# A change to a kernel

A Trainium2 kernel in raw Bass. Each change is traced through the code before it is run; then its result is given, and at the end why.

## The inputs

From the reference program:

~~~python
kernel_name = 'mk_cond_seq_d4_seqx_r8_7e983a'
~~~

The reference program's inputs, by name, type and shape:

~~~text
x: float32 [32, 32, 128]
itok_B_0_15: int32 [32]
itok_B_34_63: int32 [32]
fside_Bx16xSxS_0: float32 [32, 16, 32, 32]
itok_B_0_7: int32 [32]
condB_gatescore: float32 [32]
mask_Bx1xSxS_bk0: bool [32, 1, 32, 32]
L0_cond_down_W: float32 [32, 128]
L0_cond_down_b: float32 [32]
L0_cond_up_W: float32 [128, 32]
L0_cond_up_b: float32 [128]
L0_cond_expert_W: float32 [16, 32, 32]
L0_cond_expert_b: float32 [16, 32]
L0_cond_domain_emb: float32 [16, 32]
L0_cond_ln_gamma: float32 [128]
L0_cond_ln_beta: float32 [128]
L1_cond_W_ada: float32 [128, 256]
L1_cond_b_ada: float32 [256]
L1_cond_Wq: float32 [128, 128]
L1_cond_bq: float32 [128]
L1_cond_Wk: float32 [128, 128]
L1_cond_bk: float32 [128]
L1_cond_Wv: float32 [128, 128]
L1_cond_bv: float32 [128]
L1_cond_Wo: float32 [128, 128]
L1_cond_bo: float32 [128]
L1_cond_W1: float32 [128, 512]
L1_cond_b1: float32 [512]
L1_cond_W2: float32 [512, 128]
L1_cond_b2: float32 [128]
L1_cond_g2: float32 [128]
L1_cond_beta2: float32 [128]
L2_cond_Wi: float32 [8, 128, 512]
L2_cond_bi: float32 [8, 512]
L2_cond_Wo: float32 [8, 512, 128]
L2_cond_bo: float32 [8, 128]
L2_cond_gamma: float32 [8, 128]
L2_cond_beta: float32 [8, 128]
L3_cond_Wq: float32 [128, 128]
L3_cond_bq: float32 [128]
L3_cond_Wk: float32 [128, 128]
L3_cond_bk: float32 [128]
L3_cond_Wv: float32 [128, 128]
L3_cond_bv: float32 [128]
L3_cond_Wo: float32 [128, 128]
L3_cond_bo: float32 [128]
L3_cond_W1: float32 [128, 512]
L3_cond_b1: float32 [512]
L3_cond_W2: float32 [512, 128]
L3_cond_b2: float32 [128]
L3_cond_gamma1: float32 [128]
L3_cond_beta1: float32 [128]
L3_cond_gamma2: float32 [128]
L3_cond_beta2: float32 [128]
~~~

## The kernel

This version passes the check below. Parts that the changes do not touch are left out, as marked.

~~~python
import math
from contextlib import ExitStack
import concourse.bass as bass
from concourse import mybir
F32 = mybir.dt.float32
I32 = mybir.dt.int32
U8 = mybir.dt.uint8
ALU = mybir.AluOpType
ACT = mybir.ActivationFunctionType
AX = mybir.AxisListType
P = 128
B, S, D = 32, 32, 128
NB = P // S
NT = B // NB
H, DH = 16, 8
HG = 4
H4 = H // HG
A = 32
E0, E2 = 16, 8
FF = 512
C = FF // P
VW = H4 * DH + H4
SLOTS = 4
EPS = 1e-5
EPS2 = 1e-12
NEG = -1e30
TWO_PI = 2 * math.pi
PI_A = 6.28125
PI_B = 0.00193500518798828125
PI_C = TWO_PI - PI_A - PI_B
ROUND = 1.5 * 2.0**23
COLS = [
# ... lines 33 to 37 left out
COL = {}
_at = 0
for _n, _w in COLS:
    COL[_n] = (_at, _w)
    _at += _w
NCOL = _at
(C_DOWN_B, C_FREQ, C_PHASE, C_IOTA, C_BV1, C_G2, C_BETA2, C_BV3, C_G31, C_B31, C_G32, C_B32) = range(12)
C_B1_1, C_B1_3 = 12, 16
ROWS = ["g0", "be0", "bqkv1", "bk1", "bv1", "bo1", "b21", "bqkv3", "bk3", "bv3", "bo3", "b23"]
ROW = {n: i * D for i, n in enumerate(ROWS)}
NROW = len(ROWS) * D
STEPS = """
ada    sp   100/2300 -    ;
fs     sp   100/2500 -    ;
wl     sp   1500/8000 -   ;
down   pe   300  -    ;
gelu0  act  300  gelu ; down
expert pe   424  -    ; gelu0
# ... lines 56 to 68 left out
xbo1   pool 417  -    ; aff_b
mask1  pool 1100 -    ; fs
qkv1   pe   750  -    ; ev_b
qkvb1  dve  470  -    ; qkv1
vw1    sp   100/2300 - ; qkvb1
vr1    sp   100/2500 - ; vw1
qkt1   dve  335  -    ; qkvb1
qbd1   pool 1001 -    ; qkt1
kex1   dve  602  -    ; qkt1
# ... lines 78 to 99 left out
fo1    pe   1050 -    ; act1
res2   dve  202  -    ; fo1 xb21
tr_d   pe   134  -    ; res2
ev_d   act  158  -    ; tr_d
xbo2   pool 417  -    ; res2 wl
e1     pe   1200 -    ; ev_d wl
eve1   act  478  -    ; e1
et     pe   481  -    ; eve1
eb     dve  602  -    ; et
# ... lines 109 to 119 left out
ev_f   act  344  -    ; tr_f
xbo3   pool 417  -    ; aff_e
qkv3   pe   750  -    ; ev_f
qkvb3  dve  470  -    ; qkv3
vw3    sp   100/2300 - ; qkvb3
vr3    sp   100/2500 - ; vw3
qkt3   dve  335  -    ; qkvb3
qbd3   pool 1001 -    ; qkt3
kex3   dve  602  -    ; qkt3
# ... lines 129 to 150 left out
fo3    pe   1050 -    ; act3
res5   dve  202  -    ; fo3 xb23
gate   dve  263  -    ; res5
store  sp   100/2000 - ; gate
"""
STEP = {}
for _line in STEPS.strip().splitlines():
# ... lines 158 to 160 left out
    STEP[_name] = (_engine, _ns[0], _ns[-1] if len(_ns) > 1 else 0, _table, _deps.split())
DRAIN = {"down": "gelu0", "expert": "ebias", "up": "res0", "tr_b": "ev_b", "qkv1": "qkvb1", "sc1": "sb1",
# ... lines 163 to 166 left out
SLOT_USES = {
    "adav": [("ada", ["aff_b"])],
    "fm": [("fs", ["sb1"])],
    "wexp": [("wl", ["e2", "aff_e"])],
    "qkv": [("qkvb1", ["qkt1", "vw1"]), ("qkvb3", ["qkt3", "vw3"])],
    "vdram": [("vw1", ["vr1"]), ("vw3", ["vr3"])],
    "qkt": [("qkt1", ["qbd1", "kex1"]), ("qkt3", ["qbd3", "kex3"])],
    "qbd": [("qbd1", ["sc1"]), ("qbd3", ["sc3"])],
# ... lines 175 to 180 left out
    "cxt": [("evct1", ["wo1"]), ("evct3", ["wo3"])],
    "hg": [("act1", ["fo1"]), ("eb", ["e2"]), ("act3", ["fo3"])],
}
TRANSFERS = {"ada": 1, "fs": 1, "wl": 2 * NB, "vw1": 1, "vr1": H4, "vw3": 1, "vr3": H4}
BANKS = 8
SIGNAL = 60
TABLE_NS = 1300
TABLE_BIAS = 15000
TILE_NS = 2000
START_NS = 14000
def plan():
    succ = {n: [] for n in STEP}
    for n, (_, _, _, _, deps) in STEP.items():
        for d in deps:
            succ[d].append(n)
    tail = {}
    for n in reversed(list(STEP)):
        _, ns, land, _, _ = STEP[n]
        tail[n] = ns + land + SIGNAL + max([tail[m] for m in succ[n]], default=0)
    starts, ends = {}, {}
    for buf, uses in SLOT_USES.items():
        for writer, readers in uses:
            starts.setdefault(writer, []).append((buf, readers))
    rank = {(n, t): tail[n] - TILE_NS * t for n in STEP for t in range(NT)}
    end = {}
    owner = {}
    bank_of, previous, order = {}, {}, []
    left = {e: [(n, t) for n in STEP for t in range(NT) if STEP[n][0] == e] for e in
            ("pe", "dve", "act", "pool", "sp")}
    free = {e: START_NS for e in left}
    free["sp"] = 0
    table = None
    held_until = [0] * BANKS
    def freed(what):
        if what not in owner:
            return 0
        readers, t = owner[what]
        times = [end.get((r, t)) for r in readers]
        return None if None in times else max(times)
    while any(left.values()):
        best = None
        for e, steps in left.items():
            for n, t in steps:
                _, ns, land, tab, deps = STEP[n]
                at = free[e]
                times = [end.get((d, t)) for d in deps]
                if None in times:
                    continue
                at = max([at] + [x + SIGNAL for x in times])
                slots = [freed((buf, t % SLOTS)) for buf, _ in starts.get(n, [])]
                if None in slots:
                    continue
                at = max([at] + [x + SIGNAL for x in slots])
                bank = None
                if n in DRAIN:
                    others = [end.get((d, t)) for d in STEP[DRAIN[n]][4] if d != n]
                    if None in others:
                        continue
                    banks = [(freed(i), i) for i in range(BANKS)]
                    banks = [(x, i) for x, i in banks if x is not None]
                    if not banks:
                        continue
                    x, bank = min(banks)
                    at = max(at, x + SIGNAL)
                cost = ns
                score = at - rank[n, t] * 1e-3
                switch = e == "act" and tab != "-" and tab != table
                if switch:
                    cost += TABLE_NS
                key = (at + (TABLE_BIAS if switch else 0), -rank[n, t])
                if best is None or True:
                    cand = (e, n, t, at, cost, bank, switch)
                    best = best or []
                    best.append(cand)
        by_engine = {}
        for c in best:
            by_engine.setdefault(c[0], []).append(c)
        choice = None
        for e, cs in by_engine.items():
            first = min(c[3] for c in cs)
            ready = [c for c in cs if c[3] <= first + WINDOW.get(e, 0)]
            pick = max(ready, key=lambda c: rank[c[1], c[2]] - (TABLE_BIAS if c[6] else 0) - (c[3] - first))
            if choice is None or pick[3] < choice[3]:
                choice = pick
        e, n, t, at, cost, bank, switch = choice
        _, ns, land, tab, deps = STEP[n]
        left[e].remove((n, t))
        order.append((n, e, t))
        if e == "act" and tab != "-":
            table = tab
        free[e] = at + cost
        end[n, t] = at + cost + land
        before = []
        for buf, readers in starts.get(n, []):
            before.append(owner.get((buf, t % SLOTS), ([], 0)))
            owner[buf, t % SLOTS] = (readers, t)
        if bank is not None:
            before.append(owner.get(bank, ([], 0)))
            owner[bank] = ([DRAIN[n]], t)
            bank_of[n, t] = bank
        previous[n, t] = [(r, bt) for readers, bt in before for r in readers]
    return order, bank_of, previous, max(end.values())
WINDOW = {"act": 1500}
ORDER, BANK_OF, PREVIOUS, PLANNED_NS = plan()
def build(nc, a, out):
    ctx = ExitStack()
    with ctx:
        def sb(name, shape, dt=F32):
            return ctx.enter_context(nc.sbuf_tensor(name, shape, dt))
        def sem(name):
            return ctx.enter_context(nc.semaphore(name))
        vdram = a["vdram"]
        bank = [ctx.enter_context(nc.psum_tensor(f"bank{i}", [P, 512], F32)) for i in range(8)]
        tab = sb("tab", [P, NCOL])
        rows = sb("rows", [P, NROW])
        up33 = sb("up33", [A + 1, D])
        evec0 = sb("evec0", [E0 + 1, 2 * A])
        idx0 = sb("idx0", [E0 + 1, B], I32)
        idx1 = sb("idx1", [P, B], I32)
        idx2 = sb("idx2", [E2, B], I32)
        gate = sb("gate", [P, NT])
        mask_u8 = sb("mask_u8", [P, NT * S], U8)
        mask_add = sb("mask_add", [P, NT, S])
        def col(name, lo=0, n=None):
            at, w = COL[name]
            return tab[:, at + lo:at + lo + (w if n is None else n)]
        def cvec(i, parts=P):
            at = COL["cvec"][0] + i
            return tab[0:parts, at:at + 1]
        def row(name, n=D):
            return rows[:, ROW[name]:ROW[name] + n]
        ident = col("ident")
# ... lines 313 to 319 left out
        f2 = sb("f2", [E2, 4, B])
        eidx = sb("eidx", [1, B], I32)
# ... lines 322 to 330 left out
        xt = sb("xt", [P, NT, P])
# ... lines 332 to 338 left out
        selv = sb("selv", [P, SLOTS, 3 * D])
# ... lines 340 to 352 left out
        evec2 = cxt[0:E2].rearrange("p k q -> p (k q)")
        ada_b = cx[0:B, 0:2].rearrange("p k q -> p (k q)")
        wexp = sb("wexp", [P, SLOTS, NB, 2 * FF])
        done = {name: sem("done_" + name) for name in STEP if STEP[name][0] != "sp"}
        loaded = {n: sem("loaded_" + n) for n in
                  ("xt", "x", "tab0", "tab1", "tab3", "rows", "small0", "small1", "idx2", "evec2", "gate", "mask")}
        landed = {n: [sem(f"landed_{n}_{k}") for k in range(SLOTS)] for n in TRANSFERS}
        eidx_ready = sem("eidx_ready")
        oh0_ready = sem("oh0_ready")
        oh2_ready = sem("oh2_ready")
        angle_ready = sem("angle_ready")
        silu_ready = sem("silu_ready")
        wsel_mm = sem("wsel_mm")
        bias0_mm = sem("bias0_mm")
        wsel_ready = sem("wsel_ready")
# ... lines 368 to 372 left out
        dchain = sem("dve_chain")
        achain = sem("act_chain")
        pchain = sem("pool_chain")
        stored = sem("stored")
        def arrived(eng, name, t):
            eng.wait_ge(landed[name][t % SLOTS], 16 * TRANSFERS[name] * (t // SLOTS + 1))
        def reuse(eng, name, t):
            for reader, rt in PREVIOUS[name, t]:
                if reader in landed:
                    arrived(eng, reader, rt)
                else:
                    eng.wait_ge(done[reader], rt + 1)
        block = ctx.enter_context(nc.Block())
        @block.sync
        def _(sp):
            t1 = COL["wqkv1"][0]
            t3 = COL["wqkv3"][0]
            sp.dma_start(idx2[:], bass.AP(a["idx2"].tensor, 0, [[0, E2], [1, B]])).then_inc(loaded["idx2"], 16)
            sp.dma_start(idx0[:], bass.AP(a["idx0"].tensor, 0, [[0, E0 + 1], [1, B]])).then_inc(loaded["small0"], 16)
            sp.dma_start(tab[:, 0:t1], a["tab"][:, 0:t1]).then_inc(loaded["tab0"], 16)
            sp.dma_start(experts0, a["experts0"]).then_inc(loaded["small0"], 16)
            sp.dma_start(evec0[:], a["evec0"]).then_inc(loaded["small0"], 16)
            sp.dma_start(xt[:].rearrange("p t s -> p (t s)"), a["xt"]).then_inc(loaded["xt"], 16)
            sp.dma_start(up33[:], a["up33"]).then_inc(loaded["small0"], 16)
            sp.dma_start(x_in[:], a["x"].rearrange("t p d -> p t d")).then_inc(loaded["x"], 16)
            sp.dma_start(idx1[:], bass.AP(a["idx1"].tensor, 0, [[0, P], [1, B]])).then_inc(loaded["small1"], 16)
            sp.dma_start(ada_b, bass.AP(a["ada_b"].tensor, 0, [[0, B], [1, 2 * D]])).then_inc(loaded["small1"], 16)
            sp.dma_start(rows[:], bass.AP(a["rows"].tensor, 0, [[0, P], [1, NROW]])).then_inc(loaded["rows"], 16)
            sp.dma_start(tab[:, t1:t3], a["tab"][:, t1:t3]).then_inc(loaded["tab1"], 16)
            sp.dma_start(mask_u8[:], a["mask"]).then_inc(loaded["mask"], 16)
            sp.dma_start(evec2, a["evec2"]).then_inc(loaded["evec2"], 16)
            sp.dma_start(gate[:], a["gate"]).then_inc(loaded["gate"], 16)
            sp.dma_start(tab[:, t3:NCOL], a["tab"][:, t3:NCOL]).then_inc(loaded["tab3"], 16)
            for name, engine, t in ORDER:
                if engine != "sp":
                    continue
                k = t % SLOTS
                layer = name[-1]
                if name != "store":
                    reuse(sp, name, t)
                    sig = landed[name][k]
                if name == "ada":
                    if t == 0:
                        sp.wait_ge(emb_ready, 1)
                    for_tokens = emb[t * NB:(t + 1) * NB, None, :].broadcast_to([NB, S, 2 * D])
                    sp.dma_start(adav[:, k, :], for_tokens).then_inc(sig, 16)
                elif name == "fs":
                    sp.dma_start(fm[:, k].rearrange("p h k -> p (h k)"), a["fside"][t]).then_inc(sig, 16)
                elif name == "wl":
                    if t == 0:
                        sp.wait_ge(eidx_ready, 1)
                    for b in range(NB):
                        e = sp.value_load(eidx[0:1, t * NB + b:t * NB + b + 1], min_val=0, max_val=E2 - 1)
                        sp.dma_start(wexp[:, k, b, :],
                                     a["wexp"][bass.ds(e, 1), :, :].rearrange("o p n -> (o p) n")).then_inc(sig, 16)
                        sp.dma_start(selv[b * S:(b + 1) * S, k, :],
                                     a["eout2"][bass.ds(e, 1), :].broadcast_to([S, 3 * D])).then_inc(sig, 16)
                elif name in ("vw1", "vw3"):
                    sp.wait_ge(done["qkvb" + layer], t + 1)
                    sp.dma_start(vdram[k], qkv[:, k, 2 * D:3 * D]).then_inc(sig, 16)
                elif name in ("vr1", "vr3"):
                    arrived(sp, "vw" + layer, t)
                    for h in range(H4):
                        sp.dma_start(vrep[h * S:(h + 1) * S, k],
                                     vdram[k].rearrange("(b s) d -> s b d", b=NB)).then_inc(sig, 16)
                elif name == "store":
                    sp.wait_ge(done["gate"], t + 1)
                    sp.dma_start(out[t], nrm[:, t, :]).then_inc(stored, 16)
            sp.wait_ge(stored, 16 * NT)
        @block.tensor
        def _(pe):
            pe.wait_ge(loaded["small0"], 64)
            pe.wait_ge(oh0_ready, 1)
            for o in range(A):
                mm = pe.matmul(bank[3 + o // 16][0:A, (o % 16) * B:(o % 16 + 1) * B],
                               experts0[:, o * A:(o + 1) * A], oh0[:, 0, :], start=True, stop=True)
            mm.then_inc(wsel_mm, 1)
            pe.matmul(bank[5][0:A, 0:B], evec0[:, 0:A], oh0[:, 0, :], start=True, stop=False)
            pe.matmul(bank[5][0:A, 0:B], evec0[:, A:2 * A], oh0[:, 1, :], start=False, stop=True).then_inc(bias0_mm, 1)
            def once_emb():
                pe.wait_ge(silu_ready, 1)
                pe.wait_ge(loaded["tab0"], 16)
                pe.matmul(bank[6][0:B, 0:2 * D], silu_t[:], col("w_ada"), start=True, stop=True).then_inc(emb_mm, 1)
            def once_bi():
                pe.wait_ge(oh2_ready, 1)
                pe.wait_ge(loaded["evec2"], 16)
                for c in range(C):
                    mm = pe.matmul(bank[7][:, c * B:(c + 1) * B], evec2[:, c * P:(c + 1) * P], oh2[:],
                                   start=True, stop=True)
                mm.then_inc(bi_mm, 1)
# ... lines 463 to 465 left out
            pe.wait_ge(emb_ready, 1)
            pe.wait_ge(bi_ready, 1)
            pe.wait_ge(preset, 4)
            pe.wait_ge(loaded["xt"], 16)
            def transpose(dst, src):
                return pe.transpose(dst, src, ident)
            for name, engine, t in ORDER:
                if engine != "pe":
# ... lines 474 to 488 left out
                elif name in ("tr_b", "tr_d"):
                    pe.wait_ge(done["aff_b" if name == "tr_b" else "res2"], t + 1)
                    mm = transpose(ps[:, 0:P], res[:, t, :])
                elif name in ("tr_c", "tr_f", "tr_g"):
                    pe.wait_ge(done["norm_" + layer], t + 1)
                    mm = transpose(ps[:, 0:P], nrm[:, t, :])
                elif name in ("qkv1", "qkv3"):
                    pe.wait_ge(loaded["tab" + layer], 16)
                    pe.wait_ge(done["ev_b" if layer == "1" else "ev_f"], t + 1)
                    mm = pe.matmul(ps[:, 0:3 * D], xt[:, t, :], col("wqkv" + layer), start=True, stop=True)
                elif name in ("sc1", "sc3"):
# ... lines 500 to 523 left out
                elif name in ("ff1", "ff3"):
                    pe.wait_ge(done["ev_c" if layer == "1" else "ev_g"], t + 1)
                    for c in range(C):
                        mm = pe.matmul(ps[:, c * P:(c + 1) * P], col("w1" + layer, c * P, P), xt[:, t, :],
# ... lines 528 to 532 left out
                                       start=(c == 0), stop=(c == C - 1))
                elif name == "e1":
                    pe.wait_ge(done["ev_d"], t + 1)
                    arrived(pe, "wl", t)
                    for b in range(NB):
                        mm = pe.matmul(ps[b * S:(b + 1) * S, :], xt[:, t, b * S:(b + 1) * S],
                                       wexp[:, k, b, 0:FF], start=True, stop=True, tile_position=(0, b * S))
                elif name == "et":
                    pe.wait_ge(done["eve1"], t + 1)
# ... lines 542 to 552 left out
        def _(act):
            chain = [0]
            def link(ins):
                chain[0] += 1
                ins.then_inc(achain, 1)
                act.wait_ge(achain, chain[0])
            act.wait_ge(angle_ready, 1)
            link(act.activation(silu_t[:], ang[:, 0, :], ACT.Sin))
            act.activation(silu_t[:], silu_t[:], ACT.Silu).then_inc(silu_ready, 1)
            act.wait_ge(preset, 4)
            act.wait_ge(loaded["tab0"], 16)
            table = ["none"]
            for name, engine, t in ORDER:
                if engine != "act":
                    continue
                k = t % SLOTS
                layer = name[-1]
# ... lines 570 to 608 left out
                elif name == "eve1":
                    act.wait_ge(done["e1"], t + 1)
                    ins = act.activation(pt[:, k].rearrange("p c q -> p (c q)"), bank[BANK_OF["e1", t]][:], ACT.Copy)
                elif name == "gelu2":
# ... lines 613 to 617 left out
        def _(dve):
            chain = [0]
            def link(ins):
                chain[0] += 1
                ins.then_inc(dchain, 1)
                dve.wait_ge(dchain, chain[0])
            dve.memset(hid2[A:A + 1, :, :], 1.0).then_inc(preset, 1)
            dve.memset(eps[:, 0:1], EPS).then_inc(preset, 1)
            dve.memset(eps[:, 1:2], EPS2).then_inc(preset, 1)
            dve.wait_ge(loaded["idx2"], 16)
            link(dve.tensor_copy(f2[:, 0, :], idx2[:]))
            link(dve.tensor_scalar(f2[:, 1, :], f2[:, 0, :], 0.0, float(E2), ALU.is_lt, ALU.mult))
            link(dve.tensor_tensor(f2[:, 2, :], f2[:, 0, :], f2[:, 1, :], ALU.add))
            link(dve.tensor_scalar(f2[:, 3, :], f2[:, 2, :], 0.0, float(E2 - 1), ALU.max, ALU.min))
            dve.tensor_copy(eidx[:], f2[0:1, 3, :]).then_inc(eidx_ready, 1)
            dve.wait_ge(loaded["small0"], 64)
            dve.wait_ge(loaded["tab0"], 16)
            link(dve.tensor_copy(f0[:, 0, :], idx0[:]))
            link(dve.tensor_scalar(f0[:, 1, :], f0[:, 0, :], 0.0, float(E0 - 1), ALU.max, ALU.min))
            link(dve.tensor_tensor(f0[:, 2, :], f0[:, 0, :], f0[:, 1, :], ALU.not_equal))
            link(dve.tensor_scalar(f0[:, 3, :], f0[:, 2, :], float(E0 + 1), None, ALU.mult))
            link(dve.tensor_tensor(f0[:, 2, :], f0[:, 1, :], f0[:, 3, :], ALU.add))
            link(dve.tensor_scalar(f0[:, 3, :], f0[:, 2, :], float(E0), None, ALU.min))
            dve.tensor_scalar(oh0[:, 0, :], f0[:, 3, :], cvec(C_IOTA, E0 + 1), None, ALU.is_equal)
            dve.tensor_scalar(oh0[:, 1, :], f0[:, 1, :], cvec(C_IOTA, E0 + 1), None, ALU.is_equal).then_inc(oh0_ready, 1)
            dve.wait_ge(loaded["small1"], 32)
            link(dve.tensor_copy(ang[:, 0, :], idx1[:]))
            link(dve.tensor_scalar(ang[:, 1, :], ang[:, 0, :], 40.0, cvec(C_FREQ), ALU.mult, ALU.mult))
            link(dve.tensor_scalar(ang[:, 2, :], ang[:, 1, :], cvec(C_PHASE), 1.0 / TWO_PI, ALU.add, ALU.mult))
            link(dve.tensor_scalar(ang[:, 3, :], ang[:, 2, :], ROUND, ROUND, ALU.add, ALU.subtract))
            link(dve.scalar_tensor_tensor(ang[:, 0, :], ang[:, 3, :], -PI_A, ang[:, 1, :], ALU.mult, ALU.add))
            link(dve.scalar_tensor_tensor(ang[:, 1, :], ang[:, 3, :], -PI_B, ang[:, 0, :], ALU.mult, ALU.add))
            link(dve.scalar_tensor_tensor(ang[:, 2, :], ang[:, 3, :], -PI_C, ang[:, 1, :], ALU.mult, ALU.add))
            link(dve.tensor_scalar(ang[:, 1, :], ang[:, 2, :], cvec(C_PHASE), 3.1415925, ALU.add, ALU.min))
            dve.tensor_scalar(ang[:, 0, :], ang[:, 1, :], -3.1415925, None, ALU.max).then_inc(angle_ready, 1)
            dve.tensor_scalar(oh2[:], f2[:, 3, :], cvec(C_IOTA, E2), None, ALU.is_equal).then_inc(oh2_ready, 1)
            dve.wait_ge(wsel_mm, 1)
            for n in range(2):
                dve.tensor_copy(wsel[:, 16 * n:16 * n + 16, :].rearrange("a o b -> a (o b)"), bank[3 + n][0:A, :])
            dve.wait_ge(bias0_mm, 1)
            dve.tensor_copy(bias0[:], bank[5][0:A, 0:B]).then_inc(wsel_ready, 1)
            dve.wait_ge(emb_mm, 1)
            dve.tensor_tensor(emb[:], bank[6][0:B, 0:2 * D], ada_b, ALU.add).then_inc(dchain, 1)
            chain[0] += 1
            dve.wait_ge(dchain, chain[0])
            dve.tensor_scalar(emb[:, 0:D], emb[:, 0:D], 1.0, None, ALU.add).then_inc(emb_ready, 1)
            dve.wait_ge(bi_mm, 1)
            dve.tensor_copy(bi_sel[:].rearrange("p c b -> p (c b)"), bank[7][:, 0:C * B]).then_inc(bi_ready, 1)
            dve.wait_ge(wsel_ready, 1)
            dve.wait_ge(preset, 4)
            dve.wait_ge(loaded["x"], 16)
            dve.wait_ge(loaded["rows"], 16)
            dve.wait_ge(loaded["gate"], 16)
            prev_norm = {"a": "res0", "b": "aff_a", "c": "res1", "e": "res3", "f": "aff_e", "g": "res4"}
            for name, engine, t in ORDER:
# ... lines 673 to 754 left out
                elif name == "res3":
                    dve.wait_ge(done["e2"], t + 1)
                    dve.wait_ge(done["xbo2"], t + 1)
                    ins = dve.tensor_tensor(res[:, t, :], bank[BANK_OF["e2", t]][:, 0:D], resb[:, t, :], ALU.add)
                elif name == "res5":
# ... lines 760 to 768 left out
        def _(pool):
            chain = [0]
            def link(ins):
                chain[0] += 1
                ins.then_inc(pchain, 1)
                pool.wait_ge(pchain, chain[0])
            pool.wait_ge(loaded["tab0"], 16)
            pool.tensor_copy(
                vbd[:].rearrange("p k b g w -> p (k b g) w")[:, :, H4 * DH:VW],
                col("seq_mask")[:, None, :].broadcast_to([P, SLOTS * NB * HG, H4])).then_inc(preset, 1)
            pool.wait_ge(loaded["mask"], 16)
            link(pool.tensor_scalar(mask_add[:].rearrange("p t k -> p (t k)"), mask_u8[:], NEG, None, ALU.mult))
            pool.wait_ge(loaded["rows"], 16)
            for name, engine, t in ORDER:
                if engine != "pool":
                    continue
                k = t % SLOTS
                layer = name[-1]
                reuse(pool, name, t)
                if name == "aff_a":
                    pool.wait_ge(done["norm_a"], t + 1)
                    link(pool.tensor_tensor(res[:, t, :], nrm[:, t, :], row("g0"), ALU.mult))
                    ins = pool.tensor_tensor(res[:, t, :], res[:, t, :], row("be0"), ALU.add)
                elif name == "aff_e":
                    pool.wait_ge(done["norm_e"], t + 1)
                    link(pool.tensor_tensor(res[:, t, :], nrm[:, t, :], selv[:, k, D:2 * D], ALU.mult))
                    link(pool.tensor_tensor(res[:, t, :], res[:, t, :], selv[:, k, 2 * D:3 * D], ALU.add))
                    ins = pool.tensor_copy(x_in[:, t, :], res[:, t, :])
                elif name in ("xbo1", "xbo3"):
                    pool.wait_ge(done["aff_b" if layer == "1" else "aff_e"], t + 1)
                    ins = pool.tensor_tensor(resb[:, t, :], res[:, t, :], row("bo" + layer), ALU.add)
                elif name == "mask1":
                    arrived(pool, "fs", t)
                    ins = pool.tensor_tensor(fm[:, k], fm[:, k], mask_add[:, t, None, :].broadcast_to([P, H, S]),
                                             ALU.add)
                elif name in ("qbd1", "qbd3"):
                    pool.wait_ge(done["qkt" + layer], t + 1)
                    at = COL["cvec"][0] + 20
                    ins = pool.tensor_tensor(qbd[:, k], qkt[:, k, 0, :, None, :].broadcast_to([P, HG, NB, S]),
                                             tab[:, None, at:at + NB, None].broadcast_to([P, HG, NB, S]), ALU.mult)
                elif name in ("sub1", "sub3"):
                    pool.wait_ge(done["mx" + layer], t + 1)
                    ins = pool.tensor_tensor(sc[:, k], sc[:, k], mx[:, t, :, None].broadcast_to([P, H, S]),
                                             ALU.subtract)
                elif name == "xb21":
                    pool.wait_ge(done["res1"], t + 1)
                    ins = pool.tensor_tensor(resb[:, t, :], res[:, t, :], row("b21"), ALU.add)
                elif name == "xbo2":
                    pool.wait_ge(done["res2"], t + 1)
                    arrived(pool, "wl", t)
                    ins = pool.tensor_tensor(resb[:, t, :], res[:, t, :], selv[:, k, 0:D], ALU.add)
                elif name == "xb23":
                    pool.wait_ge(done["res4"], t + 1)
                    link(pool.tensor_tensor(resb[:, t, :], res[:, t, :], row("b23"), ALU.add))
                    ins = pool.tensor_tensor(resb[:, t, :], resb[:, t, :], x_in[:, t, :], ALU.subtract)
                ins.then_inc(done[name], 1)
def kernel(**inputs):
# ... lines 826 to 830 left out
    f = np.float32
    def cols(a):
        return np.ascontiguousarray(a.reshape(-1, P).T)
    def chunks(w):
        return w.reshape(C, P, -1).transpose(1, 0, 2).reshape(P, -1)
    p = np.arange(P)
    cvec = np.zeros((P, 32), f)
# ... lines 838 to 851 left out
    parts = {
        "ident": np.eye(P, dtype=f), "down_wt": v["L0_cond_down_W"].T, "seq_mask": seq_mask,
        "head_mask": ((p[:, None] % S) // DH == np.arange(H4)[None, :]).astype(f), "cvec": cvec,
        "w_ada": v["L1_cond_W_ada"],
        "causal": np.where(np.arange(S)[None, :] <= (p % S)[:, None], 0.0, NEG).astype(f),
    }
# ... lines 858 to 861 left out
    tab = np.concatenate([parts[n] for n, _ in COLS], 1)
    rows = np.concatenate([v[n] for n in (
        "L0_cond_ln_gamma", "L0_cond_ln_beta", "L1_cond_bq", "L1_cond_bk", "L1_cond_bv", "L1_cond_bo", "L1_cond_b2",
        "L3_cond_bq", "L3_cond_bk", "L3_cond_bv", "L3_cond_bo", "L3_cond_b2")])
    experts0 = np.concatenate([v["L0_cond_expert_W"].reshape(E0, A * A), np.eye(A, dtype=f).reshape(1, A * A)])
    evec0 = np.concatenate([np.concatenate([v["L0_cond_expert_b"], v["L0_cond_domain_emb"]], 1),
                            np.zeros((1, 2 * A), f)])
# ... lines 869 to 886 left out
    for name, x in laid.items():
        x = np.ascontiguousarray(x)
        arrays[f"in_{name}"] = x
        aps[name] = nc.dram_tensor(f"in_{name}", x.shape, _mybir.dt.from_np(x.dtype), kind="ExternalInput").ap()
    out = nc.dram_tensor("out_0", (NT, P, D), _mybir.dt.float32, kind="ExternalOutput").ap()
    aps["vdram"] = nc.dram_tensor("vdram", (SLOTS, P, D), _mybir.dt.float32, kind="Internal").ap()
# ... lines 893 to 896 left out
~~~

## The check

Each version is built for the chip and then run in the instruction-level simulator with its race detector on. The run must end, and the outputs must be finite and agree with the reference within bounds. A version can fail by a data race, a semaphore race, a deadlock, NaN or inf, wrong values, a read of memory that it has not written, or a refusal by the build. The simulator fills memory that was never written with NaN and refuses most reads of bytes that still belong to an earlier tile. The race detector takes semaphore waits and drains, with what follows from them, as order. Queue order serves between TensorE's matmuls and transposes, except in the row-tile case below; on another engine it does not order a compute instruction's write after an earlier compute instruction's read, whatever the distance. It also counts as data races, when nothing orders them, two engines on one PSUM bank and 32-partition quadrant, reads included; two matmuls from different row tiles of one tiling mode into one bank and quadrant; and two Pool instructions in which different Q7 cores both read or both write the same 16 partitions, the cores being counted from each operand's start partition. A wait on an engine's compute instruction covers its earlier compute instructions. Most reads of SBUF or PSUM bytes last written under another tensor's name are refused, padding included.

## Change 1, to the kernel above

~~~diff
--- before.py
+++ after.py
@@ -47,9 +47,12 @@
 ROW = {n: i * D for i, n in enumerate(ROWS)}
 NROW = len(ROWS) * D
 STEPS = """
-ada    sp   100/2300 -    ;
-fs     sp   100/2500 -    ;
-wl     sp   1500/8000 -   ;
+ada    sp   100/600 -    ;
+fs     sp   100/1000 -    ;
+wl0    sp   500/2100 -    ; wl2@-1
+wl1    sp   500/2100 -    ; wl3@-1
+wl2    sp   500/2100 -    ; wl0
+wl3    sp   500/2100 -    ; wl1
 down   pe   300  -    ;
 gelu0  act  300  gelu ; down
 expert pe   424  -    ; gelu0
@@ -70,8 +73,8 @@
 mask1  pool 1100 -    ; fs
 qkv1   pe   750  -    ; ev_b
 qkvb1  dve  470  -    ; qkv1
-vw1    sp   100/2300 - ; qkvb1
-vr1    sp   100/2500 - ; vw1
+vw1    sp   100/300  -    ; qkvb1
+vr1    sp   400/1200 -    ; vw1
 qkt1   dve  335  -    ; qkvb1
 qbd1   pool 1001 -    ; qkt1
 kex1   dve  602  -    ; qkt1
@@ -101,8 +104,8 @@
 res2   dve  202  -    ; fo1 xb21
 tr_d   pe   134  -    ; res2
 ev_d   act  158  -    ; tr_d
-xbo2   pool 417  -    ; res2 wl
-e1     pe   1200 -    ; ev_d wl
+xbo2   pool 417  -    ; res2 wl2 wl3
+e1     pe   1200 -    ; ev_d wl2 wl3
 eve1   act  478  -    ; e1
 et     pe   481  -    ; eve1
 eb     dve  602  -    ; et
@@ -121,8 +124,8 @@
 xbo3   pool 417  -    ; aff_e
 qkv3   pe   750  -    ; ev_f
 qkvb3  dve  470  -    ; qkv3
-vw3    sp   100/2300 - ; qkvb3
-vr3    sp   100/2500 - ; vw3
+vw3    sp   100/300  -    ; qkvb3
+vr3    sp   400/1200 -    ; vw3
 qkt3   dve  335  -    ; qkvb3
 qbd3   pool 1001 -    ; qkt3
 kex3   dve  602  -    ; qkt3
@@ -151,7 +154,7 @@
 fo3    pe   1050 -    ; act3
 res5   dve  202  -    ; fo3 xb23
 gate   dve  263  -    ; res5
-store  sp   100/2000 - ; gate
+store  sp   100/300  -    ; gate
 """
 STEP = {}
 for _line in STEPS.strip().splitlines():
@@ -167,7 +170,7 @@
 SLOT_USES = {
     "adav": [("ada", ["aff_b"])],
     "fm": [("fs", ["sb1"])],
-    "wexp": [("wl", ["e2", "aff_e"])],
+    "wexp": [("wl0", ["e2", "aff_e"])],
     "qkv": [("qkvb1", ["qkt1", "vw1"]), ("qkvb3", ["qkt3", "vw3"])],
     "vdram": [("vw1", ["vr1"]), ("vw3", ["vr3"])],
     "qkt": [("qkt1", ["qbd1", "kex1"]), ("qkt3", ["qbd3", "kex3"])],
@@ -181,36 +184,38 @@
     "cxt": [("evct1", ["wo1"]), ("evct3", ["wo3"])],
     "hg": [("act1", ["fo1"]), ("eb", ["e2"]), ("act3", ["fo3"])],
 }
-TRANSFERS = {"ada": 1, "fs": 1, "wl": 2 * NB, "vw1": 1, "vr1": H4, "vw3": 1, "vr3": H4}
+TRANSFERS = {"ada": 1, "fs": 1,  "vw1": 1, "vr1": H4, "vw3": 1, "vr3": H4}
 BANKS = 8
 SIGNAL = 60
+DMA_NS = 2000
 TABLE_NS = 1300
 TABLE_BIAS = 15000
 TILE_NS = 2000
-START_NS = 14000
+START_NS = 11000
 def plan():
     succ = {n: [] for n in STEP}
     for n, (_, _, _, _, deps) in STEP.items():
         for d in deps:
-            succ[d].append(n)
+            if "@" not in d:
+                succ[d].append(n)
     tail = {}
     for n in reversed(list(STEP)):
         _, ns, land, _, _ = STEP[n]
         tail[n] = ns + land + SIGNAL + max([tail[m] for m in succ[n]], default=0)
-    starts, ends = {}, {}
+    starts = {}
     for buf, uses in SLOT_USES.items():
         for writer, readers in uses:
             starts.setdefault(writer, []).append((buf, readers))
     rank = {(n, t): tail[n] - TILE_NS * t for n in STEP for t in range(NT)}
     end = {}
     owner = {}
-    bank_of, previous, order = {}, {}, []
+    bank_of, previous, started, order = {}, {}, {}, []
     left = {e: [(n, t) for n in STEP for t in range(NT) if STEP[n][0] == e] for e in
             ("pe", "dve", "act", "pool", "sp")}
     free = {e: START_NS for e in left}
     free["sp"] = 0
     table = None
-    held_until = [0] * BANKS
+    dma_free = 0
     def freed(what):
         if what not in owner:
             return 0
@@ -218,58 +223,48 @@
         times = [end.get((r, t)) for r in readers]
         return None if None in times else max(times)
     while any(left.values()):
-        best = None
+        choice = None
         for e, steps in left.items():
+            able, seen = [], set()
             for n, t in steps:
+                if n in seen:
+                    continue
+                seen.add(n)
                 _, ns, land, tab, deps = STEP[n]
-                at = free[e]
-                times = [end.get((d, t)) for d in deps]
-                if None in times:
-                    continue
-                at = max([at] + [x + SIGNAL for x in times])
-                slots = [freed((buf, t % SLOTS)) for buf, _ in starts.get(n, [])]
-                if None in slots:
-                    continue
-                at = max([at] + [x + SIGNAL for x in slots])
+                inputs = [end.get((d, t)) for d in deps if "@" not in d]
+                inputs += [end.get((d[:-3], t - 1)) for d in deps if "@" in d and t > 0]
+                freed_at = [freed((buf, t % SLOTS)) for buf, _ in starts.get(n, [])]
                 bank = None
                 if n in DRAIN:
-                    others = [end.get((d, t)) for d in STEP[DRAIN[n]][4] if d != n]
-                    if None in others:
+                    inputs += [end.get((d, t)) for d in STEP[DRAIN[n]][4] if d != n]
+                    open_banks = [(x, i) for i, x in enumerate(map(freed, range(BANKS))) if x is not None]
+                    if not open_banks:
                         continue
-                    banks = [(freed(i), i) for i in range(BANKS)]
-                    banks = [(x, i) for x, i in banks if x is not None]
-                    if not banks:
-                        continue
-                    x, bank = min(banks)
-                    at = max(at, x + SIGNAL)
-                cost = ns
-                score = at - rank[n, t] * 1e-3
-                switch = e == "act" and tab != "-" and tab != table
-                if switch:
-                    cost += TABLE_NS
-                key = (at + (TABLE_BIAS if switch else 0), -rank[n, t])
-                if best is None or True:
-                    cand = (e, n, t, at, cost, bank, switch)
-                    best = best or []
-                    best.append(cand)
-        by_engine = {}
-        for c in best:
-            by_engine.setdefault(c[0], []).append(c)
-        choice = None
-        for e, cs in by_engine.items():
-            first = min(c[3] for c in cs)
-            ready = [c for c in cs if c[3] <= first + WINDOW.get(e, 0)]
-            pick = max(ready, key=lambda c: rank[c[1], c[2]] - (TABLE_BIAS if c[6] else 0) - (c[3] - first))
-            if choice is None or pick[3] < choice[3]:
-                choice = pick
-        e, n, t, at, cost, bank, switch = choice
-        _, ns, land, tab, deps = STEP[n]
+                    x, bank = min(open_banks)
+                    freed_at.append(x)
+                if None in inputs or None in freed_at:
+                    continue
+                at = max([free[e]] + [x + SIGNAL for x in inputs + freed_at])
+                able.append((at, n, t, bank, e == "act" and tab not in ("-", table)))
+            if not able:
+                continue
+            first = min(c[0] for c in able)
+            pick = max((c for c in able if c[0] <= first + WINDOW.get(e, 0)),
+                       key=lambda c: rank[c[1], c[2]] - TABLE_BIAS * c[4] - (c[0] - first))
+            if choice is None or pick[0] < choice[1][0]:
+                choice = e, pick
+        e, (at, n, t, bank, switch) = choice
+        _, ns, land, tab, _ = STEP[n]
         left[e].remove((n, t))
         order.append((n, e, t))
         if e == "act" and tab != "-":
             table = tab
-        free[e] = at + cost
-        end[n, t] = at + cost + land
+        free[e] = at + ns + TABLE_NS * switch
+        end[n, t] = free[e]
+        if land:
+            dma_free = max(dma_free, free[e]) + land
+            end[n, t] = dma_free + DMA_NS
+        started[n, t] = at
         before = []
         for buf, readers in starts.get(n, []):
             before.append(owner.get((buf, t % SLOTS), ([], 0)))
@@ -279,9 +274,9 @@
             owner[bank] = ([DRAIN[n]], t)
             bank_of[n, t] = bank
         previous[n, t] = [(r, bt) for readers, bt in before for r in readers]
-    return order, bank_of, previous, max(end.values())
+    return order, bank_of, previous, started
 WINDOW = {"act": 1500}
-ORDER, BANK_OF, PREVIOUS, PLANNED_NS = plan()
+ORDER, BANK_OF, PREVIOUS, PLANNED = plan()
 def build(nc, a, out):
     ctx = ExitStack()
     with ctx:
@@ -355,9 +350,11 @@
         wexp = sb("wexp", [P, SLOTS, NB, 2 * FF])
         done = {name: sem("done_" + name) for name in STEP if STEP[name][0] != "sp"}
         loaded = {n: sem("loaded_" + n) for n in
-                  ("xt", "x", "tab0", "tab1", "tab3", "rows", "small0", "small1", "idx2", "evec2", "gate", "mask")}
+                  ("xt", "x", "cvec", "tab0", "tab1", "tab3", "rows", "small0", "idx0", "idx1", "idx2", "up33", "ada_b", "evec2",
+                   "gate", "mask")}
         landed = {n: [sem(f"landed_{n}_{k}") for k in range(SLOTS)] for n in TRANSFERS}
         eidx_ready = sem("eidx_ready")
+        wl_landed = [sem("wl_even_landed"), sem("wl_odd_landed")]
         oh0_ready = sem("oh0_ready")
         oh2_ready = sem("oh2_ready")
         angle_ready = sem("angle_ready")
@@ -375,10 +372,14 @@
         pchain = sem("pool_chain")
         stored = sem("stored")
         def arrived(eng, name, t):
+            if name.startswith("wl"):
+                piece = t * NB + int(name[-1])
+                eng.wait_ge(wl_landed[piece % 2], 32 * (piece // 2 + 1))
+                return
             eng.wait_ge(landed[name][t % SLOTS], 16 * TRANSFERS[name] * (t // SLOTS + 1))
         def reuse(eng, name, t):
             for reader, rt in PREVIOUS[name, t]:
-                if reader in landed:
+                if STEP[reader][0] == "sp":
                     arrived(eng, reader, rt)
                 else:
                     eng.wait_ge(done[reader], rt + 1)
@@ -387,16 +388,13 @@
         def _(sp):
             t1 = COL["wqkv1"][0]
             t3 = COL["wqkv3"][0]
-            sp.dma_start(idx2[:], bass.AP(a["idx2"].tensor, 0, [[0, E2], [1, B]])).then_inc(loaded["idx2"], 16)
-            sp.dma_start(idx0[:], bass.AP(a["idx0"].tensor, 0, [[0, E0 + 1], [1, B]])).then_inc(loaded["small0"], 16)
-            sp.dma_start(tab[:, 0:t1], a["tab"][:, 0:t1]).then_inc(loaded["tab0"], 16)
+            at = COL["cvec"][0]
+            sp.dma_start(tab[:, at:at + 32], a["tab"][:, at:at + 32]).then_inc(loaded["cvec"], 16)
             sp.dma_start(experts0, a["experts0"]).then_inc(loaded["small0"], 16)
-            sp.dma_start(evec0[:], a["evec0"]).then_inc(loaded["small0"], 16)
             sp.dma_start(xt[:].rearrange("p t s -> p (t s)"), a["xt"]).then_inc(loaded["xt"], 16)
-            sp.dma_start(up33[:], a["up33"]).then_inc(loaded["small0"], 16)
+            sp.dma_start(tab[:, 0:at], a["tab"][:, 0:at]).then_inc(loaded["tab0"], 16)
+            sp.dma_start(tab[:, at + 32:t1], a["tab"][:, at + 32:t1]).then_inc(loaded["tab0"], 16)
             sp.dma_start(x_in[:], a["x"].rearrange("t p d -> p t d")).then_inc(loaded["x"], 16)
-            sp.dma_start(idx1[:], bass.AP(a["idx1"].tensor, 0, [[0, P], [1, B]])).then_inc(loaded["small1"], 16)
-            sp.dma_start(ada_b, bass.AP(a["ada_b"].tensor, 0, [[0, B], [1, 2 * D]])).then_inc(loaded["small1"], 16)
             sp.dma_start(rows[:], bass.AP(a["rows"].tensor, 0, [[0, P], [1, NROW]])).then_inc(loaded["rows"], 16)
             sp.dma_start(tab[:, t1:t3], a["tab"][:, t1:t3]).then_inc(loaded["tab1"], 16)
             sp.dma_start(mask_u8[:], a["mask"]).then_inc(loaded["mask"], 16)
@@ -410,7 +408,7 @@
                 layer = name[-1]
                 if name != "store":
                     reuse(sp, name, t)
-                    sig = landed[name][k]
+                    sig = landed[name][k] if name in landed else wl_landed[int(name[-1]) % 2]
                 if name == "ada":
                     if t == 0:
                         sp.wait_ge(emb_ready, 1)
@@ -418,15 +416,19 @@
                     sp.dma_start(adav[:, k, :], for_tokens).then_inc(sig, 16)
                 elif name == "fs":
                     sp.dma_start(fm[:, k].rearrange("p h k -> p (h k)"), a["fside"][t]).then_inc(sig, 16)
-                elif name == "wl":
-                    if t == 0:
+                elif name in ("wl0", "wl1", "wl2", "wl3"):
+                    b = int(name[-1])
+                    if t == 0 and b < 2:
                         sp.wait_ge(eidx_ready, 1)
-                    for b in range(NB):
-                        e = sp.value_load(eidx[0:1, t * NB + b:t * NB + b + 1], min_val=0, max_val=E2 - 1)
-                        sp.dma_start(wexp[:, k, b, :],
-                                     a["wexp"][bass.ds(e, 1), :, :].rearrange("o p n -> (o p) n")).then_inc(sig, 16)
-                        sp.dma_start(selv[b * S:(b + 1) * S, k, :],
-                                     a["eout2"][bass.ds(e, 1), :].broadcast_to([S, 3 * D])).then_inc(sig, 16)
+                    if b > 1:
+                        arrived(sp, f"wl{b - 2}", t)
+                    elif t > 0:
+                        arrived(sp, f"wl{b + 2}", t - 1)
+                    e = sp.value_load(eidx[0:1, t * NB + b:t * NB + b + 1], min_val=0, max_val=E2 - 1)
+                    sp.dma_start(wexp[:, k, b, :],
+                                 a["wexp"][bass.ds(e, 1), :, :].rearrange("o p n -> (o p) n")).then_inc(sig, 16)
+                    sp.dma_start(selv[b * S:(b + 1) * S, k, :],
+                                 a["eout2"][bass.ds(e, 1), :].broadcast_to([S, 3 * D])).then_inc(sig, 16)
                 elif name in ("vw1", "vw3"):
                     sp.wait_ge(done["qkvb" + layer], t + 1)
                     sp.dma_start(vdram[k], qkv[:, k, 2 * D:3 * D]).then_inc(sig, 16)
@@ -441,7 +443,7 @@
             sp.wait_ge(stored, 16 * NT)
         @block.tensor
         def _(pe):
-            pe.wait_ge(loaded["small0"], 64)
+            pe.wait_ge(loaded["small0"], 32)
             pe.wait_ge(oh0_ready, 1)
             for o in range(A):
                 mm = pe.matmul(bank[3 + o // 16][0:A, (o % 16) * B:(o % 16 + 1) * B],
@@ -451,7 +453,7 @@
             pe.matmul(bank[5][0:A, 0:B], evec0[:, A:2 * A], oh0[:, 1, :], start=False, stop=True).then_inc(bias0_mm, 1)
             def once_emb():
                 pe.wait_ge(silu_ready, 1)
-                pe.wait_ge(loaded["tab0"], 16)
+                pe.wait_ge(loaded["tab0"], 32)
                 pe.matmul(bank[6][0:B, 0:2 * D], silu_t[:], col("w_ada"), start=True, stop=True).then_inc(emb_mm, 1)
             def once_bi():
                 pe.wait_ge(oh2_ready, 1)
@@ -466,6 +468,7 @@
             pe.wait_ge(emb_ready, 1)
             pe.wait_ge(bi_ready, 1)
             pe.wait_ge(preset, 4)
+            pe.wait_ge(loaded["up33"], 16)
             pe.wait_ge(loaded["xt"], 16)
             def transpose(dst, src):
                 return pe.transpose(dst, src, ident)
@@ -533,7 +536,8 @@
                                        start=(c == 0), stop=(c == C - 1))
                 elif name == "e1":
                     pe.wait_ge(done["ev_d"], t + 1)
-                    arrived(pe, "wl", t)
+                    arrived(pe, "wl2", t)
+                    arrived(pe, "wl3", t)
                     for b in range(NB):
                         mm = pe.matmul(ps[b * S:(b + 1) * S, :], xt[:, t, b * S:(b + 1) * S],
                                        wexp[:, k, b, 0:FF], start=True, stop=True, tile_position=(0, b * S))
@@ -556,11 +560,19 @@
                 chain[0] += 1
                 ins.then_inc(achain, 1)
                 act.wait_ge(achain, chain[0])
+            def spread(name, parts, n):
+                return bass.AP(a[name].tensor, 0, [[0, parts], [1, n]])
+            act.dma_start(idx0[:], spread("idx0", E0 + 1, B)).then_inc(loaded["idx0"], 16)
+            act.dma_start(idx1[:], spread("idx1", P, B)).then_inc(loaded["idx1"], 16)
+            act.dma_start(evec0[:], a["evec0"]).then_inc(loaded["small0"], 16)
+            act.dma_start(idx2[:], spread("idx2", E2, B)).then_inc(loaded["idx2"], 16)
+            act.dma_start(up33[:], a["up33"]).then_inc(loaded["up33"], 16)
+            act.dma_start(ada_b, spread("ada_b", B, 2 * D)).then_inc(loaded["ada_b"], 16)
             act.wait_ge(angle_ready, 1)
             link(act.activation(silu_t[:], ang[:, 0, :], ACT.Sin))
             act.activation(silu_t[:], silu_t[:], ACT.Silu).then_inc(silu_ready, 1)
             act.wait_ge(preset, 4)
-            act.wait_ge(loaded["tab0"], 16)
+            act.wait_ge(loaded["tab0"], 32)
             table = ["none"]
             for name, engine, t in ORDER:
                 if engine != "act":
@@ -624,14 +636,8 @@
             dve.memset(hid2[A:A + 1, :, :], 1.0).then_inc(preset, 1)
             dve.memset(eps[:, 0:1], EPS).then_inc(preset, 1)
             dve.memset(eps[:, 1:2], EPS2).then_inc(preset, 1)
-            dve.wait_ge(loaded["idx2"], 16)
-            link(dve.tensor_copy(f2[:, 0, :], idx2[:]))
-            link(dve.tensor_scalar(f2[:, 1, :], f2[:, 0, :], 0.0, float(E2), ALU.is_lt, ALU.mult))
-            link(dve.tensor_tensor(f2[:, 2, :], f2[:, 0, :], f2[:, 1, :], ALU.add))
-            link(dve.tensor_scalar(f2[:, 3, :], f2[:, 2, :], 0.0, float(E2 - 1), ALU.max, ALU.min))
-            dve.tensor_copy(eidx[:], f2[0:1, 3, :]).then_inc(eidx_ready, 1)
-            dve.wait_ge(loaded["small0"], 64)
-            dve.wait_ge(loaded["tab0"], 16)
+            dve.wait_ge(loaded["idx0"], 16)
+            dve.wait_ge(loaded["cvec"], 16)
             link(dve.tensor_copy(f0[:, 0, :], idx0[:]))
             link(dve.tensor_scalar(f0[:, 1, :], f0[:, 0, :], 0.0, float(E0 - 1), ALU.max, ALU.min))
             link(dve.tensor_tensor(f0[:, 2, :], f0[:, 0, :], f0[:, 1, :], ALU.not_equal))
@@ -640,7 +646,7 @@
             link(dve.tensor_scalar(f0[:, 3, :], f0[:, 2, :], float(E0), None, ALU.min))
             dve.tensor_scalar(oh0[:, 0, :], f0[:, 3, :], cvec(C_IOTA, E0 + 1), None, ALU.is_equal)
             dve.tensor_scalar(oh0[:, 1, :], f0[:, 1, :], cvec(C_IOTA, E0 + 1), None, ALU.is_equal).then_inc(oh0_ready, 1)
-            dve.wait_ge(loaded["small1"], 32)
+            dve.wait_ge(loaded["idx1"], 16)
             link(dve.tensor_copy(ang[:, 0, :], idx1[:]))
             link(dve.tensor_scalar(ang[:, 1, :], ang[:, 0, :], 40.0, cvec(C_FREQ), ALU.mult, ALU.mult))
             link(dve.tensor_scalar(ang[:, 2, :], ang[:, 1, :], cvec(C_PHASE), 1.0 / TWO_PI, ALU.add, ALU.mult))
@@ -650,6 +656,12 @@
             link(dve.scalar_tensor_tensor(ang[:, 2, :], ang[:, 3, :], -PI_C, ang[:, 1, :], ALU.mult, ALU.add))
             link(dve.tensor_scalar(ang[:, 1, :], ang[:, 2, :], cvec(C_PHASE), 3.1415925, ALU.add, ALU.min))
             dve.tensor_scalar(ang[:, 0, :], ang[:, 1, :], -3.1415925, None, ALU.max).then_inc(angle_ready, 1)
+            dve.wait_ge(loaded["idx2"], 16)
+            link(dve.tensor_copy(f2[:, 0, :], idx2[:]))
+            link(dve.tensor_scalar(f2[:, 1, :], f2[:, 0, :], 0.0, float(E2), ALU.is_lt, ALU.mult))
+            link(dve.tensor_tensor(f2[:, 2, :], f2[:, 0, :], f2[:, 1, :], ALU.add))
+            link(dve.tensor_scalar(f2[:, 3, :], f2[:, 2, :], 0.0, float(E2 - 1), ALU.max, ALU.min))
+            dve.tensor_copy(eidx[:], f2[0:1, 3, :]).then_inc(eidx_ready, 1)
             dve.tensor_scalar(oh2[:], f2[:, 3, :], cvec(C_IOTA, E2), None, ALU.is_equal).then_inc(oh2_ready, 1)
             dve.wait_ge(wsel_mm, 1)
             for n in range(2):
@@ -657,6 +669,7 @@
             dve.wait_ge(bias0_mm, 1)
             dve.tensor_copy(bias0[:], bank[5][0:A, 0:B]).then_inc(wsel_ready, 1)
             dve.wait_ge(emb_mm, 1)
+            dve.wait_ge(loaded["ada_b"], 16)
             dve.tensor_tensor(emb[:], bank[6][0:B, 0:2 * D], ada_b, ALU.add).then_inc(dchain, 1)
             chain[0] += 1
             dve.wait_ge(dchain, chain[0])
@@ -772,7 +785,7 @@
                 chain[0] += 1
                 ins.then_inc(pchain, 1)
                 pool.wait_ge(pchain, chain[0])
-            pool.wait_ge(loaded["tab0"], 16)
+            pool.wait_ge(loaded["tab0"], 32)
             pool.tensor_copy(
                 vbd[:].rearrange("p k b g w -> p (k b g) w")[:, :, H4 * DH:VW],
                 col("seq_mask")[:, None, :].broadcast_to([P, SLOTS * NB * HG, H4])).then_inc(preset, 1)
@@ -815,7 +828,8 @@
                     ins = pool.tensor_tensor(resb[:, t, :], res[:, t, :], row("b21"), ALU.add)
                 elif name == "xbo2":
                     pool.wait_ge(done["res2"], t + 1)
-                    arrived(pool, "wl", t)
+                    arrived(pool, "wl2", t)
+                    arrived(pool, "wl3", t)
                     ins = pool.tensor_tensor(resb[:, t, :], res[:, t, :], selv[:, k, 0:D], ALU.add)
                 elif name == "xb23":
                     pool.wait_ge(done["res4"], t + 1)
~~~

### Trace

1. Hunks in order.
 - STEPS: `wl` becomes `wl0`..`wl3`. `wl2` depends on `wl0`, `wl3` on `wl1`, and `wl0`/`wl1` on `wl2@-1`/`wl3@-1`. DMA costs change.
 - Consumers `xbo2` and `e1` depend on `wl2 wl3`.
 - SLOT_USES: `"wexp": [("wl0", ["e2", "aff_e"])]`. TRANSFERS loses `wl`.
 - `plan()` is rewritten: `@` dependencies, one candidate tile per step name, a shared `dma_free`.
 - Semaphores: `loaded` is split into `cvec`, `idx0`, `idx1`, `up33`, `ada_b`; `wl_landed` gets two members (even, odd).
 - `arrived` and `reuse` handle `wl*`.
 - SP: `tab` is loaded in pieces, small loads leave, and `wl` runs per piece.
 - PE: `small0` 32, `tab0` 32, new `up33` wait, two arrivals in `e1`.
 - ACT: six DMAs are added, `tab0` 32.
 - DVE: the idx2 block moves, the `small0`/`tab0` waits go, and cvec, idx0, idx1 and ada_b waits come.
 - Pool: `tab0` 32, two arrivals in `xbo2`.

2. Counts of the split loads. `tab0` gets two DMAs of 16 (`tab[:, 0:at]`, `tab[:, at + 32:t1]`), and waiters ask 32. `small0` gets experts0 from SP and evec0 from ACT, and PE asks 32. Every other new name has one DMA and a wait of 16. The Trainium skill's DMA page says only the full increment means the data landed; each wait asks the full total, so none passes early.

3. Is any `cvec` read unordered now that its columns have left `tab0`?
 - DVE waits `loaded["cvec"]` before its first iota read.
 - ACT waits `angle_ready`, incremented by DVE after that wait.
 - Pool's `qbd` reads `tab[:, None, at:at + NB, None]` after `done["qkt" + layer]`, a DVE increment that also follows it.
 All three are covered.

4. Does DVE still know `tab0` before its main loop? Its direct wait is gone, but `dve.wait_ge(emb_mm, 1)` follows a matmul that PE issued after `loaded["tab0"], 32`. That supplies the order. `ada_b` has its own wait before the `emb` add. `idx2` has its wait before the moved `f2` block, and `oh2` reads `f2[:, 3, :]` after a linked write. `up33` is waited by PE before its loop.

5. ACT's DMAs are plain copies into SBUF, legal from that queue. `idx0`, `idx1`, `evec0`, `idx2`, `up33` and `ada_b` each have the same destination as before, and nothing printed writes those bytes earlier. Where `experts0` and `f0` lie is left out; their declarations are unchanged.

6. Startup deadlock? SP may block on `eidx_ready` in `wl0,0`. DVE reaches eidx after idx0, cvec, idx1 and idx2, all of which come from ACT's queue head or SP's preamble. `emb_ready` needs PE and ACT work whose loads are issued before SP's loop. No cycle appears.

7. `wl_landed` arithmetic. Piece = 4t+b, and each piece adds 32 to the semaphore of its parity.
 - wl0,0: piece 0, even, target 32. wl2,0: piece 2, even, 64. wl0,1: piece 4, 96.
 - wl3,7: piece 31, odd, 32*16 = 512.
 Could two pieces of one parity be in flight? `arrived(sp, f"wl{b - 2}", t)` precedes wl2/wl3, and `arrived(sp, f"wl{b + 2}", t - 1)` precedes wl0/wl1. Each waits its predecessor in full, so no semaphore race. `e1` waiting on wl2 and wl3 covers wl0 and wl1 by the cumulative counts.

8. Does the plan keep each parity in order, so that SP never waits for a piece it has yet to issue? `wl2@-1` is stripped by `d[:-3]` to `wl2` and looked up at t-1; `wl2` needs `wl0`, and the odd chain is alike. Order holds within each parity. None of these dependencies ties the even chain to the odd one.

9. Slot reuse: which pieces are gated when t reaches SLOTS = 4? `starts` holds only `wl0` for `wexp`. So `PREVIOUS["wl0", 4]` is [(e2, 0), (aff_e, 0)], while `PREVIOUS["wl1", 4]` is empty. `reuse(sp, "wl1", 4)` emits no wait. `wl2,4` waits for wl0,4 to land and inherits the gate. `wl1,4` waits only for wl3,3, and wl3,4 only for wl1,4. The odd chain has no gate of its own over all 8 tiles.

10. Could SP's program order supply it? Only if wl0,4, or another SP step whose wait implies e2,0 and aff_e,0 (such as vw3,0 through qkvb3), stands before wl1,4. In `plan()`, wl0,4 is not even able until e2,0 and aff_e,0 have been scheduled; `freed` returns None before that. wl1,4 is able as soon as wl3,3 has an end. SP has window 0, so the earlier `at` wins.

11. Times by the plan's constants. wl0,0: 0 to 500, transfer to 2600, end 4600. wl1,0: issued by 1000, transfer to 4700, end 6700. wl2,0 starts 4660, ends 9260; wl3,0 starts 6760, ends 11360. Each link costs about 500+2100+2000+60 = 4660, so eight odd pieces (tiles 0 to 3) end near 40 µs, somewhat later with fs, ada and vr transfers between.

12. aff_e,0 starts no engine work before START_NS 11000. Then comes a long chain, among it layer 0, norms, attention with vw1/vr1 (each with 2000 ns latency, vw1 also 300 and vr1 1200 of transfer), feed-forward, e1 1200, eve1, et, eb, e2, res3, norm_e. Many costs are left out, but there are dozens of steps with 60 ns signals, 1300 ns table loads, a 15000 bias against switches, and eight tiles sharing the engines. An end past 40 µs is likely for tile 0, though the hidden costs prevent a sum. Tiles 5 to 7 give three more chances: wl1,7 becomes able near 68 µs against aff_e,3.

13. Consequence if wl1,4 comes first. It writes `wexp[:, 0, 1, :]` and `selv[32:64, 0, :]`, while PE's e1,0/e2,0 read that slot's weights and Pool's `aff_e` reads `selv[:, 0, D:3*D]`. wl3,3 landing says nothing of e2,0 or aff_e,0. Those accesses are then unordered DMA writes against engine reads, and values of tile 0 could be lost as well; the detector meets the race first.

14. Remaining places: `vdram`, `qkv` and `fm` keep their slot entries, and `reuse` sends SP readers through `arrived` by `STEP[reader][0] == "sp"`. Pool's `xbo2` waits both parities. These close.

15. Forecast. Load splits, counts and deadlock all close. The open place is the odd chain wl1/wl3, which overwrites slot t%4 with no wait on e2 and aff_e of tile t-4, and the plan has a positive reason to run it ahead of the gated wl0. It depends on planned times partly hidden, yet looks probable: a data race on `wexp`/`selv`.

Verdict before the run: it fails with a data race (chance of passing: 22 in 100).

### Result

The version failed with a data race.

~~~text
RaceCondition: Single-core race (core 0)
WRITE(selv) without proper synchronization with prior op READ(selv) which is Pool instruction #56, but this WRITE is only synchronized with Pool instructions through #47. The current op is SDMA packets on HWDGE queue of SP (qSPDynamicHW) engines 0,1,2,3,4,5,6,7,8,9,10,11,12,13,14,15 (#97 on engine 0).
Prior Instruction I-3886 :  PL TensorTensor wait:S[wl_odd_landed]>=64 out=[dt.float32@resb_set:[[1024, 128], [1, 128]]] in=[dt.float32@res_set:[[1024, 128], [1, 128]], dt.float32@selv_set:[[1536, 128], [1, 128]]] op=AluOpType.add  update:S[done_xbo2]++1
Current Instruction I-486 :  SP DMACopy out=[dt.float32@selv_set+49152:[[1536, 32], [1, 384]], R64[SP_bcreg0_lo:SP_bcreg0_hi]] in=[dt.float32@in_eout2_set:R[SP_tmp_484][[0, 32], [1, 384]], R64[SP_bcreg0_lo:SP_bcreg0_hi]] queue=qSPDynamicHW mode=Copy oob_is_err=True cce_op=AluOpType.bypass single_packet=False ant_dge_precooked=True  update:S[wl_odd_landed]+=16
~~~

## Trying a fix

Steps 9 to 13 found this. Offset 49152 is row 32 of width 1536: piece b = 1, slot 0, so `wl1`, tile 4. Pool #56, waiting for 64, is `xbo2`, tile 0; synchronization reaches only #47. `wl1` needs its own `e2`/`aff_e` gate; `wl3` inherits it.

~~~diff
--- before.py
+++ after.py
@@ -172,4 +172,5 @@
     "fm": [("fs", ["sb1"])],
     "wexp": [("wl0", ["e2", "aff_e"])],
+    "wexp_odd": [("wl1", ["e2", "aff_e"])],
     "qkv": [("qkvb1", ["qkt1", "vw1"]), ("qkvb3", ["qkt3", "vw3"])],
     "vdram": [("vw1", ["vr1"]), ("vw3", ["vr3"])],
~~~

`reuse` now makes `wl1` of tile t wait for `e2` and `aff_e` of tile t-4. `aff_e` follows `xbo2` on Pool and `e2` follows `e1` on PE, so both tensors' readers are covered. The planner delays `wl1` likewise, so SP's order should stay free of a cycle. Counts and space are unchanged. The remaining risk is a second race the first one hid in left-out lines, or one exposed by the new order. Chance of passing: 85 in 100.

The patched version passed the check.

The run confirms that the check passes once `wl1` has its own slot entry, and that the new order still completes; it was not run on a chip. The patch cures the fault: odd loads now wait for the readers of the slot's earlier contents. It gives up just the early issue of odd loads over those readers, which was unsafe. The split into four pieces stays, and no other printed slot entry needs mending.

## Why change 1 failed

The Trainium skill's overview says that engines are unsynchronized and its SBUF page that DMA has ports of its own, so a semaphore has to order a load after the slot's readers. Before the change one `reuse` call for `wl` stood ahead of all eight DMAs of a tile. After it, that call guards the even chain alone. Without a gate on the odd chain a chip may overwrite tile 0's expert rows before they are read (not run).

The trace in hindsight. The forecast was right. Step 9 decided it, and step 10 gave the reason the plan can run the odd chain early. Step 13 named `e1`/`e2` and `aff_e` as the readers of the overwritten slot; the message names `xbo2`, which reads `selv[:, k, 0:D]` in the same slot and which that step omitted. Step 11 left the other SP steps out of its times and step 12 rested on left-out STEPS costs, so both were estimates; the result settles that SP issues an odd load with no wait before it that covers a tile 0 reader. The patched version passes with the startup, the counts and the `tab0` waits of steps 2 to 7 as the change left them.

To carry over. When one load step that owns a buffer slot is split into several chains, check that each chain's first write into the slot is ordered after the slot's readers, by a slot entry of its own or by a wait that already stands before it; that the previous load has landed does not by itself show that the old contents were read.
